# A change to a kernel

A Trainium2 kernel in raw Bass. Each change is traced through the code before it is run; then its result is given, and at the end why.

## The inputs

The reference program's inputs, by name, type and shape:

~~~text
x: float32 [16, 112, 256]
ctx_1024: float32 [16, 375, 256]
mask_Bx1xSxS2_ff1: float32 [16, 1, 112, 375]
g_xattn: float32 [2]
g_ffn: float32 [2]
L0_xattn_Wq: float32 [256, 1024]
L0_xattn_Wk: float32 [256, 1024]
L0_xattn_Wv: float32 [256, 1024]
L0_xattn_Wo: float32 [1024, 256]
L0_xattn_bo: float32 [256]
L0_ffn_w_gate: float32 [768, 256]
L0_ffn_w_up: float32 [768, 256]
L0_ffn_w_down: float32 [256, 768]
L1_xattn_wq_w: float32 [256, 256]
L1_xattn_wq_b: float32 [256]
L1_xattn_wk_w: float32 [256, 256]
L1_xattn_wk_b: float32 [256]
L1_xattn_wv_w: float32 [256, 256]
L1_xattn_wv_b: float32 [256]
L1_xattn_wo_w: float32 [256, 256]
L1_xattn_wo_b: float32 [256]
L1_ffn_norm_weight: float32 [256]
L1_ffn_router_w: float32 [8, 256]
L1_ffn_sw1: float32 [256, 1024]
L1_ffn_sb1: float32 [1024]
L1_ffn_sw2: float32 [1024, 256]
L1_ffn_sb2: float32 [256]
L1_ffn_ew1: float32 [8, 256, 1024]
L1_ffn_eb1: float32 [8, 1024]
L1_ffn_ew2: float32 [8, 1024, 256]
L1_ffn_eb2: float32 [8, 256]
~~~

## The kernel

This version passes the check below. Parts that the changes do not touch are left out, as marked.

~~~python
import concourse.bass as bass
from concourse import mybir
from contextlib import ExitStack
F32 = mybir.dt.float32
F16 = mybir.dt.float16
U32 = mybir.dt.uint32
I32 = mybir.dt.int32
ALU = mybir.AluOpType
ACT = mybir.ActivationFunctionType
AX = mybir.AxisListType
B, S, D, NC = 16, 112, 256, 375
T = B * S
KD = D // 128
NKV, KV = 3, 125
# ... lines 15 to 20 left out
FF1 = 1024
HC1 = FF1 // 128
E = 8
MAXT = (2 * T + E * 127) // 128
ROW = D + 1 + E
W1N, W2N = KD * FF1, HC1 * D
WN = W1N + W2N
CH, LB = 512, 4
# ... lines 29 to 32 left out
GW = TG * S
NP = H // 2
WS = 32.0
# ... lines 36 to 38 left out
def wait(eng, sem, n):
    if not (isinstance(n, int) and n <= 0):
        eng.wait_ge(sem, n)
class Chain:
    def __init__(self, eng, sem):
        self.eng, self.sem, self.n = eng, sem, 0
    def __call__(self, instruction):
        self.n += 1
        instruction.then_inc(self.sem, 1)
        self.eng.wait_ge(self.sem, self.n)
def make_allocators(nc, ctx):
    def sb(name, shape, dt=F32):
        return ctx.enter_context(nc.sbuf_tensor(name, shape, dt))
    def ps(name, shape, dt=F32):
        return ctx.enter_context(nc.psum_tensor(name, shape, dt))
    def sem(name):
        return ctx.enter_context(nc.semaphore(name))
# ... lines 56 to 62 left out
def setup_phase(nc, A, x_res, ident32, ident16, gates, x_in, g_in):
    with ExitStack() as ctx:
        sb, ps, sem = make_allocators(nc, ctx)
# ... lines 66 to 73 left out
        def _(pool):
# ... lines 75 to 77 left out
            for m in (ident32, ident16):
                nc.gpsimd.affine_select(out=m[:], in_=m[:], compare_op=ALU.not_equal, fill=1.0, base=0,
                                        pattern=[[-1, 128]], channel_multiplier=1).then_inc(made, 1)
def norm_phase(nc, tag, x_res, ident32, xh, xl, n_out=None, rms_w=None, quant=None, weights=((), 0), start=None,
               quantiser=None):
    with ExitStack() as ctx:
        sb, ps, sem = make_allocators(nc, ctx)
# ... lines 85 to 95 left out
        SB = 3
        stage = sb(f"{tag}_stage", [128, SB, stage_cols]) if loads else None
        arrived = [sem(f"{tag}_w_in{i}") for i in range(SB)]
        scaled, w_hi, w_lo, rms_in, tanh_done = (sem(f"{tag}_{n}") for n in (
# ... lines 100 to 188 left out
        def _(act):
# ... lines 190 to 206 left out
            if start is not None:
                _, g_in, gates, tanh_g = start
# ... lines 209 to 232 left out
def products(nc, out, pairs):
    n = len(pairs)
    for i, (wh, wl, mh, ml) in enumerate(pairs):
        nc.tensor.matmul(out, wh, mh, start=(i == 0), stop=False)
        nc.tensor.matmul(out, wh, ml, start=False, stop=False)
        last = nc.tensor.matmul(out, wl, mh, start=False, stop=(i == n - 1))
    return last
def attention0_phase(nc, A, x_res, xh, xl, ident32, tanh_g, ctx16, start):
    SC = float(DH0) ** -0.5 / (WS * WS)
    PW = 384
    with ExitStack() as ctx:
        sb, ps, sem = make_allocators(nc, ctx)
# ... lines 245 to 266 left out
        on = sb("a0_on", [S, IN0])
# ... lines 268 to 313 left out
        def _(pe):
# ... lines 315 to 354 left out
            def scores(g):
# ... lines 356 to 359 left out
                for n, (q, k) in enumerate(((qh, kh), (qh, kl), (ql, kh))):
                    for i in range(2):
                        r = slice(64 * i, 64 * i + 64)
                        mm = nc.tensor.matmul(ps_s[:, i, 0:NC], q[r, c, p, :], k[r, c, p, :],
# ... lines 364 to 366 left out
            def transposes(g):
                for i in range(2):
                    pe.wait_ge(exp_done, 2 * g + i + 1)
                    wait(pe, pt_lo, 2 * (g - 1) + i + 1)
                    for t in range(NKV):
                        mm = nc.tensor.transpose(ps_t[:, i, t * S:(t + 1) * S],
# ... lines 373 to 470 left out
        def _(dve):
            link = Chain(dve, chain)
            def low(name, b):
                i = NUMBER[name, b]
                bank, c = i % 2, b % 2
                if name == "W":
                    dve.wait_ge(job_done, i + 1)
                    nc.vector.scalar_tensor_tensor(out=x_res[:, b, :], in0=ps_j[0:S, bank, 0:D], scalar=gate[:],
                                                   in1=x_res[:, b, :], op0=ALU.mult, op1=ALU.add).then_inc(job_lo, 1)
                    return
                dve.wait_ge(job_hi, HI_NUMBER[name, b] + 1)
                if name[0] == "V":
                    h, t = int(name[1]), int(name[2])
                    hc = slice(h * 512, (h + 1) * 512)
                    last = nc.vector.tensor_tensor(vl[:, t, hc], ps_j[0:KV, bank, :], vh[:, t, hc], ALU.subtract)
                elif name[0] == "K":
                    p = int(name[1])
                    last = nc.vector.tensor_tensor(kl[:, c, p, :], ps_j[:, bank, 0:NC], kh[:, c, p, :], ALU.subtract)
                elif name[0] == "Q":
                    p = 4 * int(name[1])
                    last = nc.vector.tensor_tensor(
                        ql[:, c, p:p + 4, 0:S], ps_j[:, bank, 0:4 * S].rearrange("p (h s) -> p h s", h=4),
                        qh[:, c, p:p + 4, 0:S], ALU.subtract)
                else:
                    k = 4 * int(name[2])
                    last = nc.vector.tensor_tensor(flat(otl[:, k:k + 4, :]), ps_j[:, bank, 0:4 * S],
                                                   flat(oth[:, k:k + 4, :]), ALU.subtract)
                last.then_inc(job_lo, 1)
# ... lines 499 to 509 left out
            def normalise(g):
                b, half = g // NP, (g % NP) // 4
                hh = slice(8 * half, 8 * half + 8)
# ... lines 513 to 540 left out
def feed_forward0_phase(nc, A, x_res, xh, xl, ident32, tanh_g):
    with ExitStack() as ctx:
        sb, ps, sem = make_allocators(nc, ctx)
# ... lines 544 to 568 left out
        def _(pe):
            def group(g):
                for j in range(NJ):
                    w, o = (wup, wgt)[j // OC0], j % OC0
                    wait(pe, copied, g * NJ + (j - 5))
                    mm = products(nc, pj[:, j % 6, 0:GW], [
# ... lines 575 to 580 left out
            for t in range(B):
# ... lines 582 to 586 left out
                mm = products(nc, po[0:S, t % 2, 0:D], [
# ... lines 588 to 711 left out
class WeightQuantiser:
    NAMES = ("L0_ffn_w_up", "L0_ffn_w_gate", "L0_ffn_w_down")
    def __init__(self, nc, A, wup, wgt, wdn, ident32):
        self.nc, self.A, self.out, self.ident32 = nc, A, (wup, wgt, wdn), ident32
    def allocate(self, sb, ps, sem):
# ... lines 717 to 724 left out
        (self.chain, self.scales, self.divided, self.rounded, self.whole, self.ready, self.transposed, self.hi_done,
         self.lo_done) = (sem(f"qw_{n}") for n in ("chain", "scales", "divided", "rounded", "whole", "ready",
# ... lines 727 to 739 left out
    def spread(self, a, m):
        one = self.per_block(a, m)
# ... lines 742 to 748 left out
        link = Chain(dve, self.chain)
# ... lines 750 to 778 left out
    def transpose(self, pe):
        for n, (m, k, c0, srcs) in enumerate(self.groups):
            pe.wait_ge(self.ready, m + 1)
            wait(pe, self.lo_done, n - 3)
            for i, s in enumerate(srcs):
                mm = self.nc.tensor.transpose(self.tp[:, n % 4, i * 128:(i + 1) * 128], self.q[:, s:s + 128],
                                              self.ident32[:])
            mm.then_inc(self.transposed, 1)
# ... lines 787 to 792 left out
    def low(self, dve):
        for n, (m, k, c0, srcs) in enumerate(self.groups):
            w = 128 * len(srcs)
            dve.wait_ge(self.hi_done, n + 1)
            self.nc.vector.scalar_tensor_tensor(out=self.out[m][:, 1, k, c0:c0 + w], in0=self.tp[:, n % 4, 0:w],
                                                scalar=WS, in1=self.out[m][:, 0, k, c0:c0 + w], op0=ALU.mult,
                                                op1=ALU.subtract).then_inc(self.lo_done, 1)
def attention1_phase(nc, A, x_res, xh, xl, ident32, ident16, tanh_g, ctx16):
    SC = float(DH1) ** -0.5 / (WS * WS)
    FILL = -1.0e9 / SC
    HG = 8
    HD = HG * DH1
    VW = DH1 + 1
    PW = 384
    with ExitStack() as ctx:
        sb, ps, sem = make_allocators(nc, ctx)
# ... lines 809 to 825 left out
        s1, fill = sb("a1_s1", [S, 2, 2, NC]), sb("a1_fill", [S, 2, 2, NC])
# ... lines 827 to 831 left out
        on = sb("a1_on", [S, D])
# ... lines 833 to 841 left out
        (small_in, zeroed, own_made, scored, masked, max_ready, exp_done, p_transposed, pt_hi, hi_taken, pt_lo,
         pv_done, job_done, q_masked, job_hi, job_lo, o_ready, chain, bias_ready, bo_scaled,
         bo_added) = (sem(f"a1_{n}") for n in names)
        ctx_in = [sem(f"a1_ctx_in{i}") for i in range(2)]
        mask_in = [sem(f"a1_mask_in{i}") for i in range(2)]
# ... lines 847 to 861 left out
        def heads(p):
            base = 8 * (p // 4) + 4 * (p % 4 // 2) + p % 2
# ... lines 864 to 866 left out
        def _(sp):
            def load(b):
# ... lines 869 to 872 left out
                wait(sp, masked, NP * (b - 1))
# ... lines 874 to 880 left out
        def _(pe):
            def job(name, b):
                i, c = NUMBER[name, b], b % 2
                wait(pe, job_lo, i)
# ... lines 885 to 914 left out
            def scores(g):
# ... lines 916 to 918 left out
                wait(pe, masked, g)
                for n, (q, k) in enumerate(((qh, kh), (qh, kl), (ql, kh))):
                    for i in range(2):
                        r = 2 * (p % 4 // 2) + i
                        rows = slice(32 * r, 32 * r + 32)
                        mm = nc.tensor.matmul(ps_s[:, i, 0:NC], q[rows, c, p % 2, half, :], k[rows, c, half, :],
                                              start=(n == 0), stop=(n == 2))
                        if n == 2:
                            mm.then_inc(scored, 1)
            def transposes(g):
                wait(pe, pt_lo, g - 1)
                for i in range(2):
                    pe.wait_ge(exp_done, 2 * g + i + 1)
                    for t in range(NKV):
                        mm = nc.tensor.matmul(ps_t[:, 2 * (g % 2) + i, t * S:(t + 1) * S],
                                              p32[:, g % 2, i, t * KV:t * KV + 128], ident32[0:S, 0:S],
                                              start=(t == 0), stop=(t == NKV - 1), is_transpose=True)
                mm.then_inc(p_transposed, 1)
            def take_high(g):
                pe.wait_ge(pt_hi, g + 1)
                for i in range(2):
                    mm = nc.tensor.matmul(ps_t[:, 2 * (g % 2) + i, 0:NKV * S], neg16[0:KV, :],
                                          pt[:, g % 2, 0, i, :, 0:S], start=False, stop=True, skip_group_check=True)
                mm.then_inc(hi_taken, 1)
            def weighted_values(g):
# ... lines 944 to 946 left out
                if p == 0:
                    pe.wait_ge(job_lo, NUMBER["V0", b] + 1)
                    wait(pe, o_ready, b)
                if p == 4:
                    pe.wait_ge(job_lo, NUMBER["V1", b] + 1)
                for i, h in enumerate(heads(p)):
                    mm = products(nc, ps_o[:, h * VW:(h + 1) * VW], [
                        (pt[:, g % 2, 0, i, t, :], pt[:, g % 2, 1, i, t, :], vh[:, c, t, h, :], vl[:, c, t, h, :])
                        for t in range(NKV)])
                mm.then_inc(pv_done, 1)
# ... lines 957 to 971 left out
        def _(act):
            def high(name, b):
# ... lines 974 to 985 left out
                elif name == "Q":
# ... lines 987 to 992 left out
                    nc.scalar.activation(qh[:, c, :, :, 0:S], q32[:], ACT.Copy).then_inc(job_hi, 1)
# ... lines 994 to 998 left out
            def exponentials(g):
                for i in range(2):
                    act.wait_ge(max_ready, 2 * g + i + 1)
                    nc.scalar.activation(p32[:, g % 2, i, 0:NC], s2[:, g % 2, i, :], ACT.Exp,
                                         bias=nb[:, g % 2, i:i + 1], scale=-1.0).then_inc(exp_done, 1)
            def transposed(g):
                return ps_t[0:KV, 2 * (g % 2):2 * (g % 2) + 2, 0:NKV * S].rearrange("p i (t s) -> p i t s", t=NKV)
            def probabilities_high(g):
                act.wait_ge(p_transposed, g + 1)
                wait(act, pv_done, g - 1)
                nc.scalar.activation(pt[:, g % 2, 0, :, :, 0:S], transposed(g), ACT.Copy).then_inc(pt_hi, 1)
            def probabilities_low(g):
                act.wait_ge(hi_taken, g + 1)
                nc.scalar.activation(pt[:, g % 2, 1, :, :, 0:S], transposed(g), ACT.Copy).then_inc(pt_lo, 1)
            act.wait_ge(small_in, 32)
            nc.scalar.mul(bias[:], bias_in[:], WS).then_inc(bias_ready, 1)
# ... lines 1015 to 1029 left out
        def _(pool):
# ... lines 1031 to 1041 left out
            for b in range(B):
                nc.gpsimd.tensor_tensor(x_res[:, b, :], x_res[:, b, :], bo_g[:], ALU.add).then_inc(bo_added, 1)
        @block.vector
        def _(dve):
# ... lines 1046 to 1049 left out
            def low(name, b):
                i, c = NUMBER[name, b], b % 2
                if name == "W":
                    dve.wait_ge(job_done, i + 1)
                    dve.wait_ge(bo_added, b + 1)
                    nc.vector.scalar_tensor_tensor(out=x_res[:, b, :], in0=ps_j[0:S, 0:D], scalar=gate[:],
                                                   in1=x_res[:, b, :], op0=ALU.mult, op1=ALU.add).then_inc(job_lo, 1)
                    return
                dve.wait_ge(job_hi, HI_NUMBER[name, b] + 1)
                if name[0] == "V":
                    hh = slice(int(name[1]) * HG, int(name[1]) * HG + HG)
                    for t in range(NKV):
                        last = nc.vector.tensor_tensor(
                            vl[:, c, t, hh, 0:DH1],
                            ps_j[0:KV, t * HD:(t + 1) * HD].rearrange("p (h d) -> p h d", h=HG),
                            vh[:, c, t, hh, 0:DH1], ALU.subtract)
                elif name[0] == "K":
                    h = int(name[1])
                    last = less(kl[:, c, h, :], ps_j[:, 0:NC], bias[:, 1, h:h + 1], kh[:, c, h, :])
                elif name == "Q":
                    last = nc.vector.tensor_tensor(ql[:, c, :, :, 0:S].rearrange("p a k s -> p (a k) s"),
                                                   q32[:].rearrange("p a k s -> p (a k) s"),
                                                   qh[:, c, :, :, 0:S].rearrange("p a k s -> p (a k) s"),
                                                   ALU.subtract)
                else:
                    for k in range(KD):
                        last = less(otl[:, k, :], ps_j[:, k * S:(k + 1) * S], bias[:, 2, k:k + 1], oth[:, k, :])
                last.then_inc(job_lo, 1)
            def maxima(g):
# ... lines 1079 to 1082 left out
                wait(dve, max_ready, 2 * (g - 1))
# ... lines 1084 to 1089 left out
                wait(dve, exp_done, 2 * (g - 1))
# ... lines 1091 to 1096 left out
            def normalise(b):
# ... lines 1098 to 1100 left out
                nc.vector.tensor_tensor(on[:].rearrange("p (h d) -> p h d", h=H), o[:, :, 0:DH1],
                                        rinv[:].unsqueeze(2).to_broadcast([S, H, DH1]), ALU.mult).then_inc(o_ready, 1)
# ... lines 1103 to 1107 left out
            nc.vector.tensor_scalar(bo_g[:], bo[:], tanh_g[0:S, 1:2], None, ALU.mult).then_inc(bo_scaled, 1)
# ... lines 1109 to 1119 left out
def load_chunk(sp, A, stage, arrived, e, q):
# ... lines 1121 to 1128 left out
    sp.dma_start(dst, src).then_inc(arrived[q % LB], 16)
def router_phase(nc, A, xh, xl, rw, norm, slot_idx, tile_expert, tile_hot, wT, b2, xg, acc, stage, arrived,
                 ident32, tanh_g):
    with ExitStack() as ctx:
        sb, ps, sem = make_allocators(nc, ctx)
# ... lines 1134 to 1142 left out
        both = sb("r_both", [S, B, E], F16)
        share = sb("r_share", [S, 2, B])
        wts, tmp = sb("r_wts", [S, B, E]), sb("r_tmp", [S, B, E])
        before = sb("r_before", [S, 128], F16)
# ... lines 1147 to 1151 left out
        base = sb("r_base", [128, E])
# ... lines 1153 to 1161 left out
        (b2_in, logits, exp_done, chain, consts, both_ready, ranked, wts_ready, ones_set, transposed,
         wT_hi, b2_hi, z_set, cleared, numbered) = (sem(f"r_{n}") for n in names)
        block = ctx.enter_context(nc.Block())
        @block.sync
        def _(sp):
            sp.dma_start(b2_32[:], A["b2"]).then_inc(b2_in, 16)
# ... lines 1168 to 1170 left out
            sp.dma_start(xg.rearrange("(p r) d -> p r d", p=128),
                         zeros[:].unsqueeze(1).to_broadcast([128, MAXT, ROW])).then_inc(cleared, 16)
            sp.dma_start(acc[T:T + 128, :], zeros[:, 0:D]).then_inc(cleared, 16)
            sp.wait_ge(cleared, 32)
        @block.gpsimd
        def _(pool):
# ... lines 1177 to 1179 left out
            nc.gpsimd.affine_select(out=before[:], in_=before[:], compare_op=ALU.is_gt, fill=0.0, base=0,
                                    pattern=[[1, 128]], channel_multiplier=-1)
# ... lines 1182 to 1186 left out
            nc.gpsimd.memset(wT[:, 0], 1.0).then_inc(consts, 1)
# ... lines 1188 to 1192 left out
        def _(pe):
            for t in range(B):
                tt = slice(t * S, (t + 1) * S)
                mm = products(nc, pr[0:S, t * E:(t + 1) * E], [
                    (xh[:, k, tt], xl[:, k, tt], rw[:, 0, k, :], rw[:, 1, k, :]) for k in range(KD)])
            mm.then_inc(logits, 1)
            pe.wait_ge(consts, 1)
            pe.wait_ge(both_ready, 1)
            for i, m in enumerate((before, ones)):
                mm = nc.tensor.matmul(pc[:, i, 0:B * E], m[:], both[:].rearrange("p t e -> p (t e)"),
                                      start=True, stop=True)
            mm.then_inc(ranked, 1)
            pe.wait_ge(wts_ready, 1)
            for t in range(B):
                mm = nc.tensor.transpose(pT[0:E, t // 4, (t % 4) * S:(t % 4 + 1) * S], wts[:, t, :],
                                         ident32[0:S, 0:S])
            mm.then_inc(transposed, 1)
        @block.scalar
        def _(act):
            act.wait_ge(logits, 1)
            nc.scalar.activation(ex[:], pr[0:S, 0:B * E].rearrange("p (t e) -> p t e", t=B), ACT.Exp,
                                 scale=-1.0 / WS).then_inc(exp_done, 1)
            act.wait_ge(b2_in, 16)
            nc.scalar.activation(b2[:, 0], b2_32[:], ACT.Copy, scale=WS).then_inc(b2_hi, 1)
            act.wait_ge(consts, 1)
            act.wait_ge(transposed, 1)
            nc.scalar.activation(wT[0:E, 0].rearrange("p (g t) s -> p g (t s)", g=4), pT[0:E, :, 0:4 * S],
                                 ACT.Copy).then_inc(wT_hi, 1)
        @block.vector
        def _(dve):
# ... lines 1223 to 1233 left out
            dve.wait_ge(consts, 1)
            for i in range(2):
                link(nc.vector.tensor_tensor(hot[:, i], num_e[0:S].unsqueeze(1).to_broadcast([S, B, E]),
                                             idxf[:, :, i:i + 1].to_broadcast([S, B, E]), ALU.is_equal))
            nc.vector.tensor_tensor(both[:], hot[:, 0], hot[:, 1], ALU.add).then_inc(both_ready, 1)
            link(nc.vector.tensor_tensor(den[:], top[:, :, 0], top[:, :, 1], ALU.add))
            link(nc.vector.tensor_scalar(den[:], den[:], 1e-6, None, ALU.add))
            link(nc.vector.reciprocal(rden[:], den[:]))
            for i in range(2):
                link(nc.vector.tensor_tensor(share[:, i], top[:, :, i], rden[:], ALU.mult))
# ... lines 1244 to 1250 stand in the diff
            src, turn = count[:], 0
            for step in (1, 2, 4, 8):
                dst = sums[:, turn]
                nc.vector.tensor_copy(dst[:, 0:step], src[:, 0:step])
                link(nc.vector.tensor_tensor(dst[:, step:], src[:, step:], src[:, 0:B - step], ALU.add))
                src, turn = dst, 1 - turn
            link(nc.vector.tensor_scalar(tiles[:], src[:, B - 1], 63.5, 1.0 / 128.0, ALU.add, ALU.mult))
            link(nc.vector.tensor_scalar(tiles[:], tiles[:], MAGIC, None, ALU.add))
            link(nc.vector.tensor_scalar(tiles[:], tiles[:], -MAGIC, None, ALU.add))
            run, turn = tiles[:], 0
# ... lines 1261 to 1265 left out
            link(nc.vector.tensor_tensor(base[:], run, tiles[:], ALU.subtract))
            link(nc.vector.tensor_scalar(base[:], base[:], 128.0, None, ALU.mult))
            link(nc.vector.tensor_tensor(slot[:], src[0:S], count[0:S], ALU.subtract))
            link(nc.vector.tensor_tensor(slot[:], pc[0:S, 0, 0:B * E].rearrange("p (t e) -> p t e", t=B), slot[:],
                                         ALU.add))
            link(nc.vector.tensor_tensor(slot[:], slot[:], base[0:S].unsqueeze(1).to_broadcast([S, B, E]), ALU.add))
            for i in range(2):
                link(nc.vector.tensor_tensor(tmp[:], hot[:, i], slot[:], ALU.mult))
                link(nc.vector.tensor_reduce(pos[:, i], tmp[:], AX.X, ALU.add))
            nc.vector.tensor_copy(slot_idx[:], pos[:])
            link(nc.vector.tensor_tensor(reach[:], num_t[:].unsqueeze(2).to_broadcast([128, MAXT, E - 1]),
                                         run[:, 0:E - 1].unsqueeze(1).to_broadcast([128, MAXT, E - 1]), ALU.is_ge))
            link(nc.vector.tensor_reduce(tile_ex[:], reach[:], AX.X, ALU.add))
            nc.vector.tensor_copy(tile_expert[:], tile_ex[0:1, :])
            nc.vector.tensor_tensor(tile_hot[:], num_e[:].unsqueeze(1).to_broadcast([128, MAXT, E]),
                                    tile_ex[:].unsqueeze(2).to_broadcast([128, MAXT, E]), ALU.is_equal)
            dve.wait_ge(b2_hi, 1)
            nc.vector.scalar_tensor_tensor(out=b2[:, 1], in0=b2_32[:], scalar=WS, in1=b2[:, 0], op0=ALU.mult,
                                           op1=ALU.subtract)
# ... lines 1285 to 1306 stand in the diff
            return w[:].rearrange("p e n -> p (e n)")[:, bass.ds(e * WN + q * CH, CH)]
        @block.sync
        def _(sp):
            sp.dma_start(b1[:], A["b1T"]).then_inc(b1_in, 16)
            for q in range(LB, NCH):
                wait(sp, w_lo, q - (LB - 1))
                load_chunk(sp, A, stage, arrived, E, q)
            with sp.Fori(0, E) as e:
                for q in range(NCH):
                    sp.wait_ge(w_lo, e * NCH + (NCH + q - (LB - 1)))
                    load_chunk(sp, A, stage, arrived, e, q)
        @block.gpsimd
        def _(pool):
            for t in range(B):
                for i in range(2):
                    nc.gpsimd.indirect_dma_start(xg, bass.IndirectOffsetOnAxis(slot_idx[:, i, t:t + 1], 0),
                                                 norm[:, t, :], None).then_inc(scattered, 16)
            pool.wait_ge(scattered, 2 * B * 16)
        @block.scalar
        def _(act):
            def split(e, slot, q):
                act.wait_ge(arrived[q % LB], (e + 1) * (16 * NCH // LB) + 16 * (q // LB + 1))
                nc.scalar.activation(place(wh, slot, q), stage[:, q % LB, :], ACT.Copy, scale=WS).then_inc(w_hi, 1)
            for q in range(NCH):
                split(-1, E - 1, q)
            act.wait_ge(b1_in, 16)
            def group(g, weights):
                for j in range(HC1):
                    n = g * HC1 + j
                    act.wait_ge(up_done, n + 1)
                    wait(act, h_lo, n - 1)
                    nc.scalar.activation(h32[:, j % 2, :], p1[:, j % 4, 0:GW], ACT.Relu, bias=b1[:, E, j:j + 1],
                                         scale=1.0 / WS).then_inc(relu_done, 1)
                    act.wait_ge(relu_done, n + 1)
                    wait(act, down_done, n - (RING - 1))
                    nc.scalar.activation(hh[:, j % RING, :], h32[:, j % 2, :], ACT.Copy).then_inc(h_hi, 1)
# ... lines 1343 to 1349 left out
            act.wait_ge(down_done, NG * HC1)
            for q in range(NCH):
                split(E - 1, E - 1, q)
        @block.vector
        def _(dve):
            def split(e, slot, q):
                dve.wait_ge(w_hi, e * NCH + (NCH + q + 1))
                nc.vector.scalar_tensor_tensor(out=place(wl, slot, q), in0=stage[:, q % LB, :], scalar=WS,
                                               in1=place(wh, slot, q), op0=ALU.mult, op1=ALU.subtract
                                               ).then_inc(w_lo, 1)
            nc.vector.tensor_scalar(gate[:], tanh_g[0:S, 3:4], 1.0 / WS, None, ALU.mult).then_inc(gate_made, 1)
# ... lines 1361 to 1372 stand in the diff
                    xt = x_res[:, bass.ds(g * TG + i, 1), :].rearrange("p a d -> p (a d)")
                    nc.vector.scalar_tensor_tensor(out=xt, in0=p2[0:S, i, 0:D], scalar=gate[:], in1=xt,
                                                   op0=ALU.mult, op1=ALU.add).then_inc(added, 1)
            def group(g, weights, first=False):
                for j in range(HC1):
                    dve.wait_ge(h_hi, g * HC1 + (j + 1))
                    nc.vector.tensor_tensor(hl[:, j % RING, :], h32[:, j % 2, :], hh[:, j % RING, :], ALU.subtract
                                            ).then_inc(h_lo, 1)
                    if j == LAG - 1 and not first:
                        add(g - 1)
# ... lines 1383 to 1390 stand in the diff
                group(g, 2)
            group(NG - 1, 1)
            add(NG - 1)
            for q in range(NCH):
                split(E - 1, E - 1, q)
        @block.tensor
        def _(pe):
            w1h, w1l = (w[:, E - 1, 0:W1N].rearrange("p (k n) -> p k n", k=KD) for w in (wh, wl))
            w2h, w2l = (w[:, E - 1, W1N:].rearrange("p (k n) -> p k n", k=HC1) for w in (wh, wl))
            pe.wait_ge(w_lo, W1N // CH)
            def second(g, j):
                if j == 0:
                    wait(pe, added, g * TG)
                    for i in range(TG):
                        wt = [wT[:, part, bass.ds(g * TG + i, 1), :].rearrange("p a s -> p (a s)") for part in (0, 1)]
                        for part, (a, b) in enumerate(((0, 0), (0, 1), (1, 0))):
                            nc.tensor.matmul(p2[0:S, i, 0:D], wt[a], b2[:, b], start=(part == 0), stop=False)
                pe.wait_ge(h_lo, g * HC1 + (j + 1))
                for i in range(TG):
                    ii, r = slice(i * S, (i + 1) * S), j % RING
                    for part, (a, b) in enumerate(((hh, w2h), (hh, w2l), (hl, w2h))):
                        mm = nc.tensor.matmul(p2[0:S, i, 0:D], a[:, r, ii], b[:, j, :], start=False,
                                              stop=(j == HC1 - 1 and part == 2))
                mm.then_inc(down_done, 1)
            def group(g, first=False):
                for j in range(HC1):
                    wait(pe, relu_done, g * HC1 + (j - 3))
                    jj = slice(j * 128, (j + 1) * 128)
                    products(nc, p1[:, j % 4, 0:GW], [
                        (w1h[:, k, jj], w1l[:, k, jj], xh[:, k, bass.ds(g * GW, GW)], xl[:, k, bass.ds(g * GW, GW)])
                        for k in range(KD)]).then_inc(up_done, 1)
                    if j == LAG and first:
                        pe.wait_ge(w_lo, NCH)
                    if j >= LAG:
                        second(g, j - LAG)
                    elif not first:
                        second(g - 1, j + HC1 - LAG)
            group(0, first=True)
            with pe.Fori(1, NG) as g:
# ... lines 1430 to 1459 stand in the diff
                sp.dma_start(xt32[:, i % XR, :], xg[i * 128:(i + 1) * 128, :]).then_inc(xt_in[i % XR], 16)
                if i == XR - 1:
                    sp.dma_start(acc[0:T, :].rearrange("(t p) d -> p t d", p=S), x_res[:]).then_inc(based, 16)
            sp.wait_ge(y_out, 16 * MAXT)
            sp.dma_start(out.rearrange("t p d -> (t p) d"), acc[0:T, :]).then_inc(stored, 16)
            sp.wait_ge(stored, 16)
# ... lines 1466 to 1474 stand in the diff
                for k in range(KD):
                    mm = nc.tensor.transpose(px[:, i % 2, k * 128:(k + 1) * 128],
                                             xt32[:, i % XR, k * 128:(k + 1) * 128], ident32[:])
                mm.then_inc(x_transposed, 1)
            def up(i, j):
# ... lines 1480 to 1491 stand in the diff
                if j == 0:
                    wait(pe, y_ready, i - 1)
                if j % 4 == 0:
                    pe.wait_ge(h_lo, 2 * i + j // 4 + 1)
                at = first[i] + (W1N + j * D)
                jj, r = slice(j * 128, (j + 1) * 128), i % HR
                h, l = wfh[:, bass.ds(at, D)], wfl[:, bass.ds(at, D)]
                for n, (a, w) in enumerate(((hh, h), (hl, h), (hh, l))):
                    mm = nc.tensor.matmul(p2[:, i % 2, 0:D], a[:, r, jj], w, start=(j == 0 and n == 0),
                                          stop=(j == HC1 - 1 and n == 2))
                if j == HC1 - 1:
# ... lines 1503 to 1508 stand in the diff
                for j in range(HC1):
                    if i < MAXT:
# ... lines 1511 to 1517 stand in the diff
            def split_x(i):
# ... lines 1519 to 1534 stand in the diff
        @block.vector
        def _(dve):
            def split_x(i):
                dve.wait_ge(x_hi, i + 1)
                nc.vector.tensor_tensor(xtl[:, i % 2, :], px[:, i % 2, 0:D], xth[:, i % 2, :], ALU.subtract
                                        ).then_inc(x_lo, 1)
            def read_row(i):
                row, r = xt32[:, i % XR, :], i % 2
                dve.wait_ge(xt_in[i % XR], 16 * (i // XR + 1))
                wait(dve, row_read, i - 1)
                nc.vector.tensor_scalar(spare[:, r, :], row[:, D:D + 1], 0.0, lane[:], ALU.is_equal, ALU.mult)
                nc.vector.tensor_tensor(picked[:, r, :], row[:, D + 1:ROW], tile_hot[:, i, :], ALU.mult
                                        ).then_inc(row_parts, 1)
                dve.wait_ge(row_parts, i + 1)
                nc.vector.scalar_tensor_tensor(out=target[:, i, :], in0=spare[:, r, :], scalar=float(T),
# ... lines 1550 to 1590 stand in the diff
            for i in range(MAXT):
                pool.wait_ge(y_ready, i + 1)
                wait(pool, y_out, 16 * i)
                nc.gpsimd.indirect_dma_start(acc, bass.IndirectOffsetOnAxis(target[:, i, :], 0),
                                             y[:, i % YR, :], None, compute_op=ALU.add).then_inc(y_out, 16)
def moe_phase(nc, A, x_res, xh, xl, ident32, tanh_g, xg, acc, out):
    with ExitStack() as ctx:
        sb, ps, sem = make_allocators(nc, ctx)
# ... lines 1599 to 1605 stand in the diff
            norm = c2.enter_context(nc.sbuf_tensor("norm", [S, B, ROW], F32))
            stage = c2.enter_context(nc.sbuf_tensor("w_stage", [128, LB, CH], F32))
            arrived = [c2.enter_context(nc.semaphore(f"w_in{i}")) for i in range(LB)]
            with ExitStack() as c3:
                rms_w = c3.enter_context(nc.sbuf_tensor("rms_w", [S, D], F32))
                rw = c3.enter_context(nc.sbuf_tensor("router_w", [128, 2, KD, E], F16))
                norm_phase(nc, "n3", x_res, ident32, xh, xl, n_out=norm[:, :, 0:D], rms_w=(A["L1_ffn_norm_weight"], rms_w),
# ... lines 1613 to 1621 stand in the diff
        x_res = sb("x_res", [S, B, D])
        ident32, ident16 = sb("ident32", [128, 128]), sb("ident16", [128, 128], F16)
        gates, tanh_g = sb("gates", [128, 4]), sb("tanh_g", [128, 4])
        xh, xl = sb("xh", [128, KD, T], F16), sb("xl", [128, KD, T], F16)
        xg = nc.dram_tensor("slots_in", (MAXT * 128, ROW), F32, kind="Internal").ap()
        acc = nc.dram_tensor("sums", (T + 128, D), F32, kind="Internal").ap()
        ctx16 = nc.dram_tensor("ctx16", (B, 128, 2 * KD * NC), F16, kind="Internal").ap()
        x_in, g_in = sem("x_in"), sem("g_in")
        setup_phase(nc, A, x_res, ident32, ident16, gates, x_in, g_in)
        attention0_phase(nc, A, x_res, xh, xl, ident32, tanh_g, ctx16, (x_in, g_in, gates, tanh_g))
        feed_forward0_phase(nc, A, x_res, xh, xl, ident32, tanh_g)
        attention1_phase(nc, A, x_res, xh, xl, ident32, ident16, tanh_g, ctx16)
        clear_semaphores(nc)
        moe_phase(nc, A, x_res, xh, xl, ident32, tanh_g, xg, acc, out)
def lay_out(inputs, np):
    g = {k: np.ascontiguousarray(v) for k, v in inputs.items()}
    a = {
        "x": g["x"].reshape(T, D),
        "ctxT": g["ctx_1024"].reshape(B * NC, D).T.reshape(KD, 128, B * NC),
        "g_xattn": g["g_xattn"],
        "g_ffn": g["g_ffn"],
    }
    a["mask"] = g["mask_Bx1xSxS2_ff1"].reshape(B, S, NC)
    a["L1_qkv_bT"] = np.stack([g[f"L1_xattn_{n}_b"] for n in ("wq", "wk", "wv")]).reshape(3, KD, 128).transpose(2, 0, 1)
# ... lines 1646 to 1651 stand in the diff
              "L0_ffn_w_up", "L0_ffn_w_down", "L1_xattn_wq_w", "L1_xattn_wk_w", "L1_xattn_wv_w", "L1_xattn_wo_w",
              "L1_xattn_wo_b", "L1_ffn_norm_weight"):
        a[n] = g[n]
    return {k: np.ascontiguousarray(v) for k, v in a.items()}
def kernel(**inputs):
    import numpy as _np
    import concourse.bacc as _bacc
    from concourse import mybir as _mybir
    from concourse.bass_utils import run_bass_kernel_spmd as _run
    nc = _bacc.Bacc("TRN2", target_bir_lowering=False, num_devices=1)
# ... lines 1662 to 1669 left out
~~~

## The check

Each version is built for the chip and then run in the instruction-level simulator with its race detector on. The run must end, and the outputs must be finite and agree with the reference within bounds. A version can fail by a data race, a semaphore race, a deadlock, NaN or inf, wrong values, a read of memory that it has not written, or a refusal by the build. The simulator fills memory that was never written with NaN and refuses most reads of bytes that still belong to an earlier tile.

## Change 1, to the kernel above

~~~diff
--- before.py
+++ after.py
@@ -1244,7 +1244,7 @@
                 link(nc.vector.tensor_tensor((wts, tmp)[i][:], hot[:, i],
                                              share[:, i].unsqueeze(2).to_broadcast([S, B, E]), ALU.mult))
             link(nc.vector.tensor_tensor(wts[:], wts[:], tmp[:], ALU.add))
-            nc.vector.tensor_scalar(norm[:, :, D + 1:ROW], wts[:], tanh_g[0:S, 3:4], 1.0 / WS, ALU.mult, ALU.mult
+            nc.vector.tensor_scalar(norm[:, :, D + 1:ROW], wts[:], tanh_g[0:S, 3:4], 1.0 / (WS * WS), ALU.mult, ALU.mult
                                     ).then_inc(wts_ready, 1)
             dve.wait_ge(ranked, 1)
             link(nc.vector.tensor_copy(count[:], pc[:, 1, 0:B * E].rearrange("p (t e) -> p t e", t=B)))
@@ -1285,22 +1285,20 @@
             dve.wait_ge(wT_hi, 1)
             nc.vector.tensor_tensor(wT[0:E, 1].rearrange("p (g t) s -> p g (t s)", g=4), pT[0:E, :, 0:4 * S],
                                     wT[0:E, 0].rearrange("p (g t) s -> p g (t s)", g=4), ALU.subtract)
-def shared_expert_phase(nc, A, x_res, xh, xl, norm, wh, wl, wT, b2, slot_idx, tile_hot, tile_b1, xg, stage, arrived,
-                        tanh_g):
+def shared_expert_phase(nc, A, x_res, xh, xl, norm, wh, wl, wT, b2, slot_idx, tile_hot, xg, stage, arrived, tanh_g):
     LAG, RING = 3, 4
     PER = NCH // 4
     with ExitStack() as ctx:
         sb, ps, sem = make_allocators(nc, ctx)
         b1 = sb("s_b1", [128, E + 1, HC1])
-        bsel = sb("s_bsel", [128, MAXT, E])
         gate = sb("s_gate", [S, 1])
         h32 = sb("s_h32", [128, 2, GW])
         hh, hl = sb("s_hh", [128, RING, GW], F16), sb("s_hl", [128, RING, GW], F16)
         p1 = ps("s_p1", [128, 4, 512])
         p2 = ps("s_p2", [128, TG, 512])
-        names = ("b1_in", "w_hi", "w_lo", "up_done", "relu_done", "h_hi", "h_lo", "down_done", "bias_chain",
+        names = ("b1_in", "w_hi", "w_lo", "up_done", "relu_done", "h_hi", "h_lo", "down_done",
                  "added", "gate_made", "scattered")
-        (b1_in, w_hi, w_lo, up_done, relu_done, h_hi, h_lo, down_done, bias_chain, added, gate_made,
+        (b1_in, w_hi, w_lo, up_done, relu_done, h_hi, h_lo, down_done, added, gate_made,
          scattered) = (sem(f"s_{n}") for n in names)
         block = ctx.enter_context(nc.Block())
         def place(w, e, q):
@@ -1361,12 +1359,6 @@
             for q in range(NCH):
                 split(-1, E - 1, q)
             dve.wait_ge(gate_made, 1)
-            link = Chain(dve, bias_chain)
-            def choose_bias(j):
-                link(nc.vector.scalar_tensor_tensor(out=bsel[:], in0=tile_hot[:], scalar=WS,
-                                                    in1=b1[:, 0:E, j].unsqueeze(1).to_broadcast([128, MAXT, E]),
-                                                    op0=ALU.mult, op1=ALU.mult))
-                link(nc.vector.tensor_reduce(tile_b1[:, :, j], bsel[:], AX.X, ALU.add))
             def add(g):
                 dve.wait_ge(down_done, g * HC1 + HC1)
                 for i in range(TG):
@@ -1383,8 +1375,6 @@
                     if j // 4 < weights:
                         for q in range(j % 4 * PER, (j % 4 + 1) * PER):
                             split(g * 2 + j // 4, g * 2 + j // 4, q)
-                    if first:
-                        choose_bias(j)
             dve.wait_ge(b1_in, 16)
             group(0, 2, first=True)
             with dve.Fori(1, NG - 1) as g:
@@ -1430,30 +1420,36 @@
                 group(g)
             for j in range(HC1 - LAG, HC1):
                 second(NG - 1, j)
-def routed_experts_phase(nc, x_res, wh, wl, tile_expert, tile_hot, tile_b1, xg, acc, out, ident32):
+def routed_experts_phase(nc, x_res, wh, wl, A, tile_expert, tile_hot, xg, acc, out, ident32):
     XR, HR, YR = 3, 3, 3
     LAG = 2
     with ExitStack() as ctx:
         sb, ps, sem = make_allocators(nc, ctx)
         xt32 = sb("e_xt32", [128, XR, ROW])
         xth, xtl = sb("e_xth", [128, 2, D], F16), sb("e_xtl", [128, 2, D], F16)
-        hb, h32 = sb("e_hb", [128, 2, 512]), sb("e_h32", [128, 2, 512])
         hh, hl = sb("e_hh", [128, HR, FF1], F16), sb("e_hl", [128, HR, FF1], F16)
         y = sb("e_y", [128, YR, D])
+        b32, b32h = sb("e_b32", [36, FF1 * E // 4]), sb("e_b32h", [36, FF1 * E // 4], F16)
+        b1r = sb("e_b1r", [36, FF1 * E // 4], F16)
+        spread = sb("e_spread", [36, 512], F16)
         lane = sb("e_lane", [128, 1])
         spare, picked = sb("e_spare", [128, 2, 1]), sb("e_picked", [128, 2, E])
         share, target = sb("e_share", [128, MAXT, 1]), sb("e_target", [128, MAXT, 1], U32)
         px = ps("e_px", [128, 2, 512])
         p1 = ps("e_p1", [128, 4, 512])
         p2 = ps("e_p2", [128, 2, 512])
-        names = ("x_transposed", "x_hi", "x_lo", "up_done", "biased", "relu_done", "h_hi", "h_lo", "down_done",
-                 "y_ready", "y_out", "based", "laned", "row_parts", "row_read", "stored")
-        (x_transposed, x_hi, x_lo, up_done, biased, relu_done, h_hi, h_lo, down_done, y_ready, y_out, based, laned,
-         row_parts, row_read, stored) = (sem(f"e_{n}") for n in names)
+        names = ("x_transposed", "x_hi", "x_lo", "up_done", "h_hi", "h_lo", "down_done",
+                 "y_ready", "y_out", "based", "laned", "row_parts", "row_read", "stored", "rows_in", "b_set", "b_hi", "b_lo", "spread_set", "spread_made")
+        (x_transposed, x_hi, x_lo, up_done, h_hi, h_lo, down_done, y_ready, y_out, based, laned,
+         row_parts, row_read, stored, rows_in, b_set, b_hi, b_lo, spread_set,
+         spread_made) = (sem(f"e_{n}") for n in names)
         xt_in = [sem(f"e_xt_in{i}") for i in range(XR)]
         block = ctx.enter_context(nc.Block())
         @block.sync
         def _(sp):
+            for r in (0, 32):
+                sp.dma_start(b32[r:r + 4, :].rearrange("j (e c p) -> j e c p", e=E, c=2),
+                             A["eb1"].rearrange("e (c j p) -> j e c p", c=2, j=4)).then_inc(rows_in, 16)
             for i in range(MAXT):
                 wait(sp, x_transposed, i - XR + 1)
                 wait(sp, row_read, i - XR + 1)
@@ -1466,9 +1462,10 @@
         @block.tensor
         def _(pe):
             wfh, wfl = (w[:].rearrange("p e n -> p (e n)") for w in (wh, wl))
-            first = {}
+            first, at_b = {}, {}
             def expert(i):
-                first[i] = pe.snap(pe.value_load(tile_expert[0:1, i:i + 1], min_val=0, max_val=E - 1) * WN)
+                e = pe.value_load(tile_expert[0:1, i:i + 1], min_val=0, max_val=E - 1)
+                first[i], at_b[i] = pe.snap(e * WN), pe.snap(e * 256)
             def transpose(i):
                 pe.wait_ge(xt_in[i % XR], 16 * (i // XR + 1))
                 wait(pe, x_lo, i - 1)
@@ -1480,12 +1477,16 @@
                 if j == 0:
                     pe.wait_ge(x_lo, i + 1)
                 if j % 4 == 0:
-                    wait(pe, biased, 2 * (i - 2) + j // 4 + 1)
+                    wait(pe, h_lo, 2 * (i - 2) + j // 4 + 1)
+                    nc.tensor.matmul(p1[:, 2 * (i % 2) + j // 4, :], b1r[:, bass.ds(at_b[i] + j // 4 * 128, 128)],
+                                     spread[:], start=True, stop=False)
                 at = [first[i] + (k * FF1 + j * 128) for k in range(KD)]
-                mm = products(nc, p1[:, 2 * (i % 2) + j // 4, (j % 4) * 128:(j % 4 + 1) * 128], [
-                    (wfh[:, bass.ds(at[k], 128)], wfl[:, bass.ds(at[k], 128)],
-                     xth[:, i % 2, k * 128:(k + 1) * 128], xtl[:, i % 2, k * 128:(k + 1) * 128])
-                    for k in range(KD)])
+                to = p1[:, 2 * (i % 2) + j // 4, (j % 4) * 128:(j % 4 + 1) * 128]
+                for k in range(KD):
+                    kk = slice(k * 128, (k + 1) * 128)
+                    h, l = wfh[:, bass.ds(at[k], 128)], wfl[:, bass.ds(at[k], 128)]
+                    for n, (w, a) in enumerate(((h, xth), (h, xtl), (l, xth))):
+                        mm = nc.tensor.matmul(to, w, a[:, i % 2, kk], start=False, stop=(j % 4 == 3 and k == KD - 1 and n == 2))
                 if j % 4 == 3:
                     mm.then_inc(up_done, 1)
             def down(i, j):
@@ -1503,6 +1504,8 @@
                     mm.then_inc(down_done, 1)
             expert(0)
             transpose(0)
+            pe.wait_ge(b_lo, 1)
+            pe.wait_ge(spread_made, 2)
             for i in range(MAXT + LAG):
                 if i + 1 < MAXT:
                     expert(i + 1)
@@ -1511,7 +1514,7 @@
                         up(i, j)
                     if i >= LAG:
                         down(i - LAG, j)
-                    if j == HC1 // 2 and i + 1 < MAXT:
+                    if j == HC1 // 2 - 1 and i + 1 < MAXT:
                         transpose(i + 1)
         @block.scalar
         def _(act):
@@ -1519,16 +1522,16 @@
                 act.wait_ge(x_transposed, i + 1)
                 wait(act, up_done, 2 * (i - 1))
                 nc.scalar.activation(xth[:, i % 2, :], px[:, i % 2, 0:D], ACT.Copy).then_inc(x_hi, 1)
+            act.wait_ge(rows_in, 32)
+            act.wait_ge(b_set, 1)
+            nc.scalar.activation(b1r[0:4], b32[0:4], ACT.Copy, scale=WS).then_inc(b_hi, 1)
+            nc.scalar.activation(b32h[32:36], b32[32:36], ACT.Copy, scale=WS).then_inc(b_hi, 1)
             split_x(0)
             for i in range(MAXT):
                 for c in range(2):
-                    n = i * 2 + c
-                    act.wait_ge(biased, n + 1)
-                    wait(act, h_lo, n - 1)
-                    nc.scalar.activation(h32[:, c, :], hb[:, c, :], ACT.Relu, scale=1.0 / WS).then_inc(relu_done, 1)
-                    act.wait_ge(relu_done, n + 1)
+                    act.wait_ge(up_done, 2 * i + c + 1)
                     wait(act, down_done, i - HR + 1)
-                    nc.scalar.activation(hh[:, i % HR, c * 512:(c + 1) * 512], h32[:, c, :], ACT.Copy
+                    nc.scalar.activation(hh[:, i % HR, c * 512:(c + 1) * 512], p1[:, 2 * (i % 2) + c, :], ACT.Relu
                                          ).then_inc(h_hi, 1)
                     if c == 0 and i + 1 < MAXT:
                         split_x(i + 1)
@@ -1550,41 +1553,45 @@
                                                in1=row[:, D:D + 1], op0=ALU.add, op1=ALU.add)
                 nc.vector.tensor_reduce(share[:, i, :], picked[:, r, :], AX.X, ALU.add).then_inc(row_read, 1)
             def low(i, c):
-                n = i * 2 + c
-                dve.wait_ge(h_hi, n + 1)
-                nc.vector.tensor_tensor(hl[:, i % HR, c * 512:(c + 1) * 512], h32[:, c, :],
-                                        hh[:, i % HR, c * 512:(c + 1) * 512], ALU.subtract).then_inc(h_lo, 1)
+                dve.wait_ge(h_hi, 2 * i + c + 1)
+                wait(dve, down_done, i - HR + 1)
+                nc.vector.scalar_tensor_tensor(out=hl[:, i % HR, c * 512:(c + 1) * 512], in0=p1[:, 2 * (i % 2) + c, :],
+                                               scalar=0.0, in1=hh[:, i % HR, c * 512:(c + 1) * 512], op0=ALU.max,
+                                               op1=ALU.subtract).then_inc(h_lo, 1)
             def result(i):
                 dve.wait_ge(down_done, i + 1)
                 dve.wait_ge(row_read, i + 1)
                 wait(dve, y_out, 16 * (i - YR + 1))
                 nc.vector.tensor_scalar(y[:, i % YR, :], p2[:, i % 2, 0:D], share[:, i, :], None, ALU.mult
                                         ).then_inc(y_ready, 1)
+            nc.vector.memset(b1r[:], 0.0).then_inc(b_set, 1)
+            dve.wait_ge(b_hi, 2)
+            nc.vector.scalar_tensor_tensor(out=b1r[32:36], in0=b32[32:36], scalar=WS, in1=b32h[32:36], op0=ALU.mult,
+                                           op1=ALU.subtract).then_inc(b_lo, 1)
             dve.wait_ge(laned, 1)
             split_x(0)
             read_row(0)
-            for i in range(MAXT + LAG):
-                if i < MAXT:
-                    for c in range(2):
-                        n = i * 2 + c
-                        dve.wait_ge(up_done, n + 1)
-                        wait(dve, relu_done, n - 1)
-                        nc.vector.tensor_tensor(
-                            hb[:, c, :].rearrange("p (j s) -> p j s", j=4),
-                            p1[:, 2 * (i % 2) + c, :].rearrange("p (j s) -> p j s", j=4),
-                            tile_b1[:, i, 4 * c:4 * c + 4].unsqueeze(2).to_broadcast([128, 4, 128]), ALU.add
-                        ).then_inc(biased, 1)
-                        if c == 0 and i + 1 < MAXT:
-                            split_x(i + 1)
-                if i >= LAG:
-                    result(i - LAG)
+            for i in range(MAXT + LAG + 1):
+                if i > LAG:
+                    result(i - LAG - 1)
+                if 1 <= i <= MAXT:
+                    low(i - 1, 1)
+                if i + 1 < MAXT:
+                    split_x(i + 1)
                 if i < MAXT:
                     low(i, 0)
-                    if i + 1 < MAXT:
-                        read_row(i + 1)
-                    low(i, 1)
+                if i + 1 < MAXT:
+                    read_row(i + 1)
         @block.gpsimd
         def _(pool):
+            nc.gpsimd.memset(spread[:], 0.0).then_inc(spread_set, 1)
+            pool.wait_ge(spread_set, 1)
+            for r in (0, 32):
+                nc.gpsimd.affine_select(out=spread[r:r + 4].rearrange("p (j s) -> p j s", j=4),
+                                        in_=spread[r:r + 4].rearrange("p (j s) -> p j s", j=4),
+                                        compare_op=ALU.not_equal, fill=1.0, base=0, pattern=[[-1, 4], [0, 128]],
+                                        channel_multiplier=1).then_inc(spread_made, 1)
+            pool.wait_ge(spread_made, 2)
             nc.gpsimd.iota(lane[:], pattern=[[0, 1]], base=0, channel_multiplier=1,
                            allow_small_or_imprecise_dtypes=True).then_inc(laned, 1)
             pool.wait_ge(based, 16)
@@ -1599,7 +1606,6 @@
         tile_hot = sb("tile_hot", [128, MAXT, E])
         slot_idx = sb("slot_idx", [S, 2, B], U32)
         tile_expert = sb("tile_expert", [1, MAXT], I32)
-        tile_b1 = sb("tile_b1", [128, MAXT, HC1])
         wT, b2 = sb("wT", [E + 1, 2, B, S], F16), sb("b2", [E + 1, 2, D], F16)
         wh, wl = sb("wh", [128, E, WN], F16), sb("wl", [128, E, WN], F16)
         with ExitStack() as c2:
@@ -1613,9 +1619,9 @@
                            weights=([(A["router_wT"], flat(rw[:, 0]), flat(rw[:, 1]))], KD * E))
                 router_phase(nc, A, xh, xl, rw, norm, slot_idx, tile_expert, tile_hot, wT, b2, xg, acc, stage,
                              arrived, ident32, tanh_g)
-            shared_expert_phase(nc, A, x_res, xh, xl, norm, wh, wl, wT, b2, slot_idx, tile_hot, tile_b1, xg, stage,
-                                arrived, tanh_g)
-        routed_experts_phase(nc, x_res, wh, wl, tile_expert, tile_hot, tile_b1, xg, acc, out, ident32)
+            shared_expert_phase(nc, A, x_res, xh, xl, norm, wh, wl, wT, b2, slot_idx, tile_hot, xg, stage, arrived,
+                                tanh_g)
+        routed_experts_phase(nc, x_res, wh, wl, A, tile_expert, tile_hot, xg, acc, out, ident32)
 def program(nc, A, out):
     with ExitStack() as ctx:
         sb, ps, sem = make_allocators(nc, ctx)
@@ -1646,6 +1652,7 @@
     a["w1"] = np.concatenate([g["L1_ffn_ew1"], g["L1_ffn_sw1"][None]])
     a["w2"] = np.concatenate([g["L1_ffn_ew2"], g["L1_ffn_sw2"][None]])
     a["b1T"] = np.concatenate([g["L1_ffn_eb1"], g["L1_ffn_sb1"][None]]).reshape(E + 1, HC1, 128).transpose(2, 0, 1)
+    a["eb1"] = g["L1_ffn_eb1"]
     a["b2"] = np.concatenate([g["L1_ffn_eb2"], g["L1_ffn_sb2"][None]])
     a["router_wT"] = g["L1_ffn_router_w"].T.reshape(KD, 128, E).transpose(1, 0, 2)
     for n in ("L0_xattn_Wq", "L0_xattn_Wk", "L0_xattn_Wv", "L0_xattn_Wo", "L0_xattn_bo", "L0_ffn_w_gate",
~~~

### Trace

1. Hunks in order.
- Router: the scale of `norm[:, :, D + 1:ROW]` goes from 1/WS to 1/(WS*WS).
- Shared expert: `bsel`, `bias_chain`, `choose_bias` and `tile_b1` go.
- Routed experts, allocation: `hb`, `h32`, `biased`, `relu_done` go; `b32`, `b32h`, `b1r` [36, 2048], `spread` [36, 512] and six semaphores come.
- SP: two bias loads. PE: `at_b`, a bias matmul opening each p1 bank, new start/stop flags, `transpose(i + 1)` after j=3.
- ACT: two bias splits; Relu goes straight from p1 to hh.
- DVE: `low` reads p1; loop reordered to MAXT+LAG+1 trips. Pool: builds `spread`.
- `moe_phase` drops `tile_b1`; `lay_out` adds `eb1`.

2. Scales. The old h was divided by WS and p2 held WS·h·w2. Now p1 = WS·(x·w1 + b1), Relu keeps WS, and p2 holds WS²·h·w2. `result` multiplies by `share`, picked from the row written with 1/(WS*WS). Does the b2 path also use that row? No: `transpose(..., wts[:, t, :], ...)` reads `wts`, which is unchanged, and the shared gate keeps 1.0/WS. The values agree. An fp16 h overflows only if h exceeds about 2047, far above normalised activations.

3. Bias layout. FF1 index = c·512 + j·128 + p, and `"e (c j p) -> j e c p"` puts it at row j, column e·256 + c·128 + p. `at_b` is e·256, and c is j//4, so e=7, c=1 ends at 1792+128+128 = 2048, inside the tensor. The matmul contracts 36 rows: out[p, col] = sum over rows of b1r[row, p]·spread[row, col]. The source's e and c steps merge (1024 = 2·512), so the load has a plain three-step pattern.

4. Contents of all 36 rows. `memset(b1r[:], 0.0)` covers rows 4..31; ACT writes rows 0..3 (high), DVE rows 32..35 (low). `spread` is zeroed whole before selection. With value p − j, `not_equal` keeps zero and fills 1.0 at p = j, over 128 columns. Does row 32 count as channel 0? The Trainium skill does not say. If it counted as 32, only the fp16 remainder of the bias would be lost, roughly one part in 2000 of b1, so this is a small residual doubt rather than a visible fault. Rows 4..31 of `b32` and `b32h` are never read.

5. Preparation order. Both loads increment `rows_in`; ACT waits for 32, the full total of both. ACT waits `b_set` 1 before writing rows 0..3, then increments `b_hi` twice. DVE waits `b_hi` 2, which carries both the loads and its own memset, then writes rows 32..35 and increments `b_lo`. All operands of that instruction start at partition 32, so the page "VectorE: DVE Perf Modes" gives no differing-quadrant hazard. Pool waits `spread_set` before the selects, which touch disjoint rows; PE waits `spread_made` 2 and `b_lo` 1. No cycle: PE has already issued `transpose(0)`, and DVE's preparation needs only ACT.

6. PSUM flags. The first matmul uses `start=True` over all 512 columns and 128 output partitions, then every product uses `start=False`. By the Trainium skill's "PSUM — Partial Sum Buffer", start clears the bits of the bank, the write sets its columns, and later writes add. All four slices therefore add to the bias. Does a stop only on the j%4==3 slice upset the group check? Attention 1's `transposes` already opens at t=0 and stops at t=2 on a different slice of the bank, without `skip_group_check`. That supports the same treatment here. p1 slices are fp32, 512 wide, one bank each; K=36 starts at partition 0, fp16 on both sides.

7. p1 reuse. Up(i, c) writes bank 2(i%2)+c after `h_lo` ≥ 2(i−2)+c+1. DVE's order of lows is (0,0), (0,1), (1,0), (1,1), so that count means low(i−2, c). Low waited on `h_hi`, hence ACT's read is ordered too, and ACT and DVE never read one bank together. For i=2, c=0 the wait is 1, low(0,0). For i=34, c=1 it is 66, low(32,1). No collision.

8. hh and hl. HR=3: ACT and DVE both wait `down_done` ≥ i−2, meaning down(i−3) is finished. Down(i, 0) and down(i, 4) wait `h_lo` 2i+1 and 2i+2. The removed `h_lo` and `relu_done` waits guarded only h32 and hb, which no longer exist.

9. x buffers. xth(i) is rewritten after `up_done` 2(i−1), so up(i−2) is finished; xtl follows through `x_hi`. px(i) waits `x_lo` i−1, split_x(i−2). Transposing after j=3 alters neither count.

10. Deadlock, first trips. DVE at i=0: split_x(1) needs ACT's split_x(1), which follows relu(0,0) and transpose(1). PE reaches both with up(0,0..3), needing only `x_lo` 1. Had transpose stayed after j=4, up(0,4) still needs nothing. Then low(0,0), read_row(1). DVE i=1: low(0,1) needs `up_done` 2, reachable on PE.

11. Middle trip i=10. result(7) needs down(7), PE trip 9; that trip needs low(7,1) from DVE trip 8 and y_ready 6, result(5), DVE trip 8. low(9,1) needs up(9) finished. split_x(11) needs PE trip 10 through j=3: h_lo 17, low(8,0); x_lo 11, split_x(10) in trip 9; down(8,0) with y_ready 7, result(6), trip 9. All precede. PE's second half needs low(8,1), h_lo 18, DVE trip 9.

12. Last trips. MAXT = (3584+1016)//128 = 35. DVE i=35 does result(32), low(34,1); i=36 result(33); i=37 result(34). PE's last down is trip 36, needing y_ready 33, result(32). SP's rows wait `row_read` i−2, met trips earlier, and `y_out` is raised by Pool behind `based` and `y_ready`.

13. Space, bytes per partition, routed phase. wh+wl 131072, x_res 16384, idents and gates 800, xh+xl 14336, tile_hot/slot_idx/tile_expert 1388, wT+b2 8192: 172172. Added: xt32 3180, xth+xtl 2048, hh+hl 12288, y 3072, bias tensors 8192+4096+4096+1024 = 17408, small ones 356. Total 210524, under about 208 KiB with about 2.3 KiB left; rounding of small tensors adds about a hundred bytes. Seven expert slots need NG=4, so TG=4 and GW=448; the old shared phase then came to about 210608, and it built. PSUM is 2+4+2 = 8 banks.

14. Names and operands. The 20 names match 20 targets in order. `e` is snapped twice right after loading. `eb1` enters `lay_out`; how A is built from it lies in left-out lines. No printed reader of `tile_b1`, `hb` or the routed phase's `h32` remains. Low has one PSUM tensor input and one SBUF input, which is legal; max(p1, 0) − hh is the intended remainder. Pool touches no PSUM.

15. Weighing. No fault was met. The riskiest new access is the accumulation of products onto the bias bank, opened by `start=True, stop=False` over the whole bank behind `wait(pe, h_lo, 2 * (i - 2) + j // 4 + 1)`. The remaining doubts are the group check and the select's channel origin. The forecast is that the version passes.

Verdict before the run: it passes the check (chance of passing: 85 in 100).

### Result

The version passed the check. It also gave the right result on a Trainium2 chip.

## Why change 1 passed

A near version failed with a data race:

~~~text
RaceCondition: Serialization hazard (Pool instruction with Q7 core 0 writing SBUF partitions 32-47 then Pool instruction with Q7 core 2 writing SBUF partitions 32-47): the earlier instruction is Pool instruction #168 and engine Pool is only synchronized with Pool instructions through #166 when the current instruction issues; two Q7 cores both reading, or both writing, the same 16 SBUF partitions at the same time can corrupt data and hang the Pool engine (seen on trn2 hardware). Make the Pool engine wait for the earlier instruction's completion before it issues the current one.
Earlier instruction:
[cut]
~~~

From that version to this one:

~~~diff
--- before.py
+++ after.py
@@ -1487,5 +1487,5 @@
                     h, l = wfh[:, bass.ds(at[k], 128)], wfl[:, bass.ds(at[k], 128)]
                     for n, (w, a) in enumerate(((h, xth), (h, xtl), (l, xth))):
-                        mm = nc.tensor.matmul(to, w, a[:, i % 2, kk], start=False, stop=(k == KD - 1 and n == 2))
+                        mm = nc.tensor.matmul(to, w, a[:, i % 2, kk], start=False, stop=(j % 4 == 3 and k == KD - 1 and n == 2))
                 if j % 4 == 3:
                     mm.then_inc(up_done, 1)
@@ -1592,4 +1592,5 @@
                                         compare_op=ALU.not_equal, fill=1.0, base=0, pattern=[[-1, 4], [0, 128]],
                                         channel_multiplier=1).then_inc(spread_made, 1)
+            pool.wait_ge(spread_made, 2)
             nc.gpsimd.iota(lane[:], pattern=[[0, 1]], base=0, channel_multiplier=1,
                            allow_small_or_imprecise_dtypes=True).then_inc(laned, 1)
~~~

The easiest place to break is Pool's short setup. `spread[r:r + 4]` with r = 32 starts at partition 32. Counted from the operand's start, Q7 core 0 writes it, in partitions 32-47. The next Pool compute instruction, the `iota` into `lane[:]`, starts at partition 0 over 128 partitions, so core 2 writes 32-47. The tensors differ, yet two cores write the same 16 partitions. `pool.wait_ge(spread_made, 2)` holds the `iota` until both selects are complete.

The near version lacks that line. Its message names core 0, then core 2, both writing 32-47, with Pool synchronized only through #166. Likely #166 is the memset covered by `pool.wait_ge(spread_set, 1)`, #168 the second select, and the current instruction the `iota`.

The rule that decides is the message's: Pool must wait for the earlier instruction's completion. The Trainium skill's "GPSIMD Engine Reference" agrees that consecutive Pool instructions are no barrier between cores.

The near version also lacks `j % 4 == 3` in `stop`. The message says nothing of it, and its effect alone was not run.

The trace in hindsight. The forecast was right, but the decisive risk was never tested. Step 5 checks Pool's memset against the selects and PE's wait on `spread_made`, then stops before the `iota`; Pool's own wait is not mentioned. Step 15 names the bias accumulation as riskiest, while the near version failed on Pool.

The semaphore counts, MAXT = 35, 210524 bytes and 20 names all recount correctly.

Step 6 argued the group check by likeness to attention 1; the pass settles that for this form. Step 13 inferred TG from the slot count and took rounding as small; the build settles the fit. Step 14 left the passing of `eb1` to unseen lines, and the run settles it. Step 4's channel origin stays open, since it put the loss within a small remainder.

To carry over. When a Pool instruction is added on an operand that starts above partition 0, count its Q7 cores from that start and compare them with its Pool neighbours, even on other tensors.
